# A change to a kernel

A Trainium2 kernel in Tile for eight cores. Each change is traced through the code before it is run; then its result is given, and at the end why.

## The inputs

From the reference program:

~~~python
kernel_name = 'mk_macaron_d2_jaxref_r8_9ac717'
~~~

The reference program's inputs, by name, type and shape, before any split over the cores:

~~~text
L0_attn_x: bfloat16 [1, 2048, 128]
L0_attn_Wq: bfloat16 [128, 128]
L0_attn_bq: bfloat16 [128]
L0_attn_Wk: bfloat16 [128, 128]
L0_attn_bk: bfloat16 [128]
L0_attn_Wv: bfloat16 [128, 128]
L0_attn_bv: bfloat16 [128]
L0_attn_Wo: bfloat16 [128, 128]
L0_attn_bo: bfloat16 [128]
L0_attn_qk_scale: bfloat16 [1, 1, 1, 1]
L0_ffn_gate_W: bfloat16 [8, 128]
L0_ffn_expert_W: bfloat16 [8, 128, 128]
L0_ffn_out_W: bfloat16 [128, 128]
L1_attn_Wqkv: bfloat16 [384, 128]
L1_attn_bqkv: bfloat16 [384]
L1_attn_Wout: bfloat16 [128, 128]
L1_attn_bout: bfloat16 [128]
L1_ffn_group_centroids: bfloat16 [8, 128]
L1_ffn_expert_centroids: bfloat16 [32, 128]
L1_ffn_bias: bfloat16 [32]
L1_ffn_wg: bfloat16 [32, 128, 256]
L1_ffn_wu: bfloat16 [32, 128, 256]
L1_ffn_wd: bfloat16 [32, 256, 128]
L1_ffn_sg: bfloat16 [128, 256]
L1_ffn_su: bfloat16 [128, 256]
L1_ffn_sd: bfloat16 [256, 128]
~~~

## The kernel

This version passes the check below. Lines that stand in the diff are not repeated here, as marked.

~~~python
import contextlib
import ml_dtypes
import numpy as np
from concourse import bass, mybir
F32 = mybir.dt.float32
BF = mybir.dt.bfloat16
ACT = mybir.ActivationFunctionType
ALU = mybir.AluOpType
# ... lines 9 to 15 stand in the diff
    p = np.arange(128)
    ident = np.eye(128, dtype=np.float32)
    tri = (p[:, None] < p[None, :]).astype(np.float32)
# ... lines 19 to 25 stand in the diff
        for h in range(2):
            pos = (h * 1024 + r * 128 + p).astype(np.float32)
# ... lines 28 to 42 stand in the diff
        ptp = es.enter_context(tc.sbuf_pool(name="ptp", bufs=6))
        sp = es.enter_context(tc.psum_pool(name="sp", bufs=2))
        op = es.enter_context(tc.psum_pool(name="op", bufs=1))
        gp = es.enter_context(tc.psum_pool(name="gp", bufs=2))
        yp = es.enter_context(tc.psum_pool(name="yp", bufs=1))
        def ct(shape, dt, name):
# ... lines 49 to 56 stand in the diff
        S.dma_start(out=cbt[:], in_=cb_d[:, :])
        identb, tri, onesb, hmaskb = cbt[:, 0:128], cbt[:, 128:256], cbt[:, 256:384], cbt[:, 384:392]
        ow = ct([128, 128], BF, "ow")
        S.dma_start(out=ow[:], in_=ins["L0_ffn_out_W"][:, :])
        ew = ct([128, 2, 128], BF, "ew")
        S.dma_start(out=ew[:], in_=ins["L0_ffn_expert_W"][0:2, :, :].rearrange("e h d -> h e d"))
        gw = ct([8, 128], BF, "gw")
        S.dma_start(out=gw[:], in_=ins["L0_ffn_gate_W"][:, :])
        wqkv0 = ct([128, 3, 128], BF, "wqkv0")
        for i, n in enumerate(["Wq", "Wk", "Wv"]):
            nc.sync.dma_start(out=wqkv0[:, i, :], in_=ins["L0_attn_" + n][:, :])
        brow0 = ct([1, 3, 128], BF, "brow0")
        for i, n in enumerate(["bq", "bk", "bv"]):
# ... lines 70 to 77 stand in the diff
        nc.sync.dma_start(out=bo_row[:, 0, :], in_=ins["L0_attn_bo"].rearrange("(o n) -> o n", o=1))
        nc.sync.dma_start(out=bo_row[:, 1, :], in_=ins["L1_attn_bout"].rearrange("(o n) -> o n", o=1))
        cen = ct([40, 128], BF, "cen")
        nc.sync.dma_start(out=cen[0:8, :], in_=ins["L1_ffn_group_centroids"][:, :])
        nc.sync.dma_start(out=cen[8:40, :], in_=ins["L1_ffn_expert_centroids"][:, :])
        eb_row = ct([1, 32], BF, "eb_row")
        nc.sync.dma_start(out=eb_row[:], in_=ins["L1_ffn_bias"].rearrange("(o n) -> o n", o=1))
        w1 = ct([128, 3, 128], BF, "w1")
        nc.sync.dma_start(out=w1[:], in_=ins["L1_attn_Wqkv"].rearrange("(s p) i -> p s i", p=128))
        brow1 = ct([1, 3, 128], BF, "brow1")
        nc.sync.dma_start(out=brow1[:], in_=ins["L1_attn_bqkv"].rearrange("(o s n) -> o s n", o=1, s=3))
        wo1 = ct([128, 128], BF, "wo1")
        nc.sync.dma_start(out=wo1[:], in_=ins["L1_attn_Wout"][:, :])
        sgw = ct([128, 256], BF, "sgw")
        suw = ct([128, 256], BF, "suw")
        sdw = ct([128, 2, 128], BF, "sdw")
        nc.sync.dma_start(out=sgw[:], in_=ins["L1_ffn_sg"][:, :])
        nc.sync.dma_start(out=suw[:], in_=ins["L1_ffn_su"][:, :])
        nc.sync.dma_start(out=sdw[:], in_=ins["L1_ffn_sd"].rearrange("(p c) d -> p c d", c=2))
        wgt = ct([128, 32, 256], BF, "wgt")
        wut = ct([128, 32, 256], BF, "wut")
        wdt = ct([128, 32, 2, 128], BF, "wdt")
        for q in range(4):
            e = slice(q * 8, q * 8 + 8)
            nc.sync.dma_start(out=wgt[:, e, :], in_=ins["L1_ffn_wg"][e].rearrange("e d h -> d e h"))
            nc.sync.dma_start(out=wut[:, e, :], in_=ins["L1_ffn_wu"][e].rearrange("e d h -> d e h"))
            nc.sync.dma_start(out=wdt[:, e, :, :], in_=ins["L1_ffn_wd"][e].rearrange("e (p c) d -> p e c d", c=2))
        mhalf = ct([128, 1], F32, "mhalf")
        G.memset(mhalf[:], -0.5)
        onesf = ct([1, 128], F32, "onesf")
        G.memset(onesf[:], 1.0)
        xs = [ct([128, 128], F32, "x%d" % h) for h in range(2)]
        for h in range(2):
# ... lines 111 to 118 stand in the diff
        wo1T = ct([128, 128], BF, "wo1T")
        cenT = ct([128, 40], F32, "cenT")
# ... lines 121 to 138 stand in the diff
            ps = pt_([128, 128], dt, "lnps")
            T.transpose(ps[:], xl[:], identf[:] if need_f32 else identb)
            xtb = wt([128, 128], BF, "xtb%d" % need_f32)
            xtf = rn = None
            if need_f32:
                xtf = wt([128, 128], F32, "xtf")
                V.tensor_copy(xtf[:], ps[:])
            V.tensor_copy(xtb[:], ps[:])
            if need_norm:
                n2 = wt([128, 1], F32, "n2")
                V.tensor_tensor(out=n2[:], in0=rs[:], in1=rs[:], op=ALU.mult)
                V.scalar_tensor_tensor(out=n2[:], in0=mv[:, 1:2], scalar=128.0, in1=n2[:], op0=ALU.mult, op1=ALU.mult)
                rn = wt([128, 1], F32, "rn")
                G.tensor_tensor(out=rn[:], in0=n2[:], in1=mhalf[:], op=ALU.pow)
                V.tensor_scalar_min(rn[:], rn[:], 1e12)
            return xtb, xtf, rn
        def ffn0(h):
            x = xs[h]
            xtb, xtf, _ = layernorm(x, True)
            yield
            lg = pt_([128, 8], F32, "lg")
            T.matmul(lg[:], lhsT=xtf[:], rhs=gwT[:], start=True, stop=True)
            o = pt_([128, 2, 128], F32, "ffo")
            T.matmul(o[:], lhsT=xtb[:], rhs=Amat[:], start=True, stop=True)
            mx = wt([128, 1], F32, "mx")
            V.tensor_reduce(out=mx[:], in_=lg[:], axis=AX.X, op=ALU.max, negate=True)
            ex = wt([128, 8], F32, "ex")
            S.activation(ex[:], lg[:], ACT.Exp, bias=mx[:])
            yield
            sm = wt([128, 1], F32, "sm")
            V.tensor_reduce(out=sm[:], in_=ex[:], axis=AX.X, op=ALU.add)
            V.reciprocal(sm[:], sm[:])
            gt = wt([128, 8], F32, "gt")
            V.tensor_scalar(out=gt[:], in0=ex[:], scalar1=sm[:], scalar2=0.3, op0=ALU.mult, op1=ALU.is_gt)
            cn = wt([128, 2], F32, "cn")
            V.tensor_reduce(out=cn[:, 1:2], in_=gt[:], axis=AX.X, op=ALU.add)
            V.tensor_scalar(out=cn[:, 0:1], in0=cn[:, 1:2], scalar1=-1.0, scalar2=8.0, op0=ALU.mult, op1=ALU.add)
            cs = wt([128, 2], F32, "cs")
            V.scalar_tensor_tensor(out=cs[:], in0=ex[:, 0:2], scalar=sm[:], in1=cn[:], op0=ALU.mult, op1=ALU.mult)
            for e in range(2):
                V.scalar_tensor_tensor(out=x[:], in0=o[:, e, :], scalar=cs[:, e:e + 1], in1=x[:], op0=ALU.mult, op1=ALU.add)
            yield
        def qkv(l, h):
            x = xs[h]
            xtb, _, _ = layernorm(x, False)
            G.tensor_tensor(out=x[:], in0=x[:], in1=biasb[l][:], op=ALU.add)
            yield
# ... lines 186 to 192 stand in the diff
            if l == 0:
                sq = wt([128, 256], F32, "sq")
                S.activation(sq[:], pq[:, 0:2, :].rearrange("p s d -> p (s d)"), ACT.Square)
                nr = wt([128, 32], F32, "nr")
                V.tensor_reduce(out=nr[:], in_=sq[:].rearrange("p (h d) -> p h d", d=8), axis=AX.X, op=ALU.add)
                S.activation(nr[:], nr[:], ACT.Sqrt)
                V.tensor_scalar_add(nr[:], nr[:], 1e-6)
                V.reciprocal(nr[:], nr[:])
                V.tensor_scalar_mul(nr[:, 0:16], nr[:, 0:16], qsb[:])
                V.tensor_tensor(out=qn3, in0=qk3, in1=nr[:].unsqueeze(2).to_broadcast([128, 32, 8]), op=ALU.mult)
            else:
                t1 = wt([128, 32, 8], F32, "t1")
                V.tensor_tensor(out=t1[:], in0=qk3, in1=per[:, h * 8:h * 8 + 8].unsqueeze(1).to_broadcast([128, 32, 8]), op=ALU.mult)
                t2 = wt([128, 32, 8], F32, "t2")
                for u in range(2):
# ... lines 208 to 233 stand in the diff
            scale = 1.0 if l == 0 else float(1.0 / np.sqrt(np.float32(8)))
            if kh == 0:
                oaccs[l, qh] = op.tile([128, 512], F32, name="oacc%d%d" % (l, qh), tag="oacc")
            oacc = oaccs[l, qh]
            pts = {}
            def av(r):
                for jp in range(2):
# ... lines 241 to 254 stand in the diff
                            lhsT=kvas[l][kh][64 * a:64 * a + 64, r, 0:128],
                            rhs=qms[l][qh][64 * a:64 * a + 64, 4 * ip:4 * ip + 4, :],
                            start=True, stop=True,
                        )
                    pt = ptp.tile([128, 2, 512], BF, name="pt", tag="pt")
                    S.activation(pt[:], st[:], ACT.Exp, scale=scale)
                    pts[r, ip] = pt
                    if ip == 1 and r > 0:
                        av(r - 1)
                    yield
            av(7)
        def post(l, h):
            x = xs[h]
            osb = wt([128, 2, 2, 128], F32, "osb")
            V.tensor_copy(osb[:].rearrange("p a b c -> p (a b c)"), oaccs[l, h][:])
            yield
            ot = pt_([128, 2, 2, 4, 32], F32, "ot")
            for jp in range(2):
                for hf in range(2):
                    T.transpose(ot[:, jp, hf, :, :], osb[:, jp, hf, :], identf[:])
            rc = wt([128, 2, 2, 4], F32, "rc")
            V.reciprocal(rc[:], ot[:, :, :, :, 16])
            at = wt([128, 128], BF, "at")
            av = at[:].rearrange("p (i j f d) -> p f j i d", i=4, j=2, f=2, d=8)
            for hf in range(2):
                V.tensor_tensor(
                    out=av[:, hf], in0=ot[:, :, hf, :, hf * 8:hf * 8 + 8],
                    in1=rc[:, :, hf, :].unsqueeze(3).to_broadcast([128, 2, 4, 8]), op=ALU.mult)
            yield
            pT = pt_([128, 128], BF, "atT_")
            T.transpose(pT[:], at[:], identb)
            atT = wt([128, 128], BF, "atT")
            V.tensor_copy(atT[:], pT[:])
            po = pt_([128, 128], F32, "po")
# ... lines 289 to 308 stand in the diff
            V.tensor_tensor(out=msv, in0=msv, in1=gm[:].unsqueeze(2).to_broadcast([128, 8, 4]), op=ALU.mult)
            V.tensor_tensor(out=msv, in0=msv, in1=pen[:].unsqueeze(2).to_broadcast([128, 8, 4]), op=ALU.add)
            yield
            e8 = wt([128, 8], F32, "e8")
# ... lines 313 to 418 stand in the diff
            V.tensor_copy(ob[:], xs[h][:])
            oall = ct([128, 8, 128], BF, "oall%d" % h)
            with tc.collective(replica_groups=CORES, shared_outs=[oall[:]], sems=1) as cc:
                (recv,) = cc.sems
                cc.remote_dma_broadcast_einops(oall[:], ob[:], remote_sem=recv, repeat="R p f -> S p R f")
                cc.wait_inc(recv, 16, acquire=[oall[:]])
            nc.sync.dma_start(
                out=outs[0][0, h * 1024:(h + 1) * 1024, :].rearrange("(r p) d -> p r d", p=128), in_=oall[:])
            yield
        def prep0():
            pw = pt_([128, 128], BF, "pw")
            T.transpose(pw[:], ow[:], identb)
            owT = wt([128, 128], BF, "owT")
            V.tensor_copy(owT[:], pw[:])
            pw = pt_([128, 8], BF, "pwg")
            T.transpose(pw[:], gw[:], identb[0:8, 0:8])
            V.tensor_copy(gwT[:], pw[:])
            pA = pt_([128, 2, 128], F32, "pA")
            for e in range(2):
                T.matmul(pA[:, e, :], lhsT=ew[:, e, :], rhs=owT[:], start=True, stop=True)
            S.mul(Amat[:], pA[:], 0.5)
        def prep_qs():
            qsf = wt([1, 1], F32, "qsf")
            V.tensor_copy(qsf[:], qsc[:])
            pqs = pt_([128, 1], F32, "pqs")
            T.matmul(pqs[:], lhsT=onesf[0:1, :], rhs=qsf[:], start=True, stop=True)
            V.tensor_copy(qsb[:], pqs[:])
        def bias_prep(l):
            bf_ = wt([1, 128], F32, "bof")
            V.tensor_copy(bf_[:], bo_row[:, l, :])
            pbb = pt_([128, 128], F32, "pbb")
# ... lines 450 to 457 stand in the diff
            V.tensor_tensor(out=cs_[:], in0=cf_[:], in1=cf_[:], op=ALU.mult)
            cn_ = wt([40, 1], F32, "cenn")
            V.tensor_reduce(out=cn_[:], in_=cs_[:], axis=AX.X, op=ALU.add)
            G.tensor_tensor(out=cn_[:], in0=cn_[:], in1=mhalf[0:40, 0:1], op=ALU.pow)
            V.tensor_scalar_min(cn_[:], cn_[:], 1e12)
            V.tensor_scalar_mul(cf_[:], cf_[:], cn_[:])
            yield
            pcn = pt_([128, 40], F32, "pcn")
            T.transpose(pcn[:], cf_[:], identf[0:40, 0:40])
            V.tensor_copy(cenT[:], pcn[:])
            ebf = wt([1, 32], F32, "ebf")
            V.tensor_copy(ebf[:], eb_row[:])
            peb = pt_([128, 32], F32, "peb")
            T.matmul(peb[:], lhsT=onesf[:], rhs=ebf[:], start=True, stop=True)
            V.tensor_copy(ebb[:], peb[:])
            yield
            pw1 = pt_([128, 3, 128], BF, "pw1")
            for i in range(3):
                T.transpose(pw1[:, i, :], w1[:, i, :], identb)
            V.tensor_copy(w1T[:], pw1[:])
            yield
            pw = pt_([128, 128], BF, "pw2")
            T.transpose(pw[:], wo1[:], identb)
            V.tensor_copy(wo1T[:], pw[:])
            bias_prep(1)
            yield
        def run(*gens):
            live = list(gens)
            while live:
                for g in list(live):
                    try:
                        next(g)
                    except StopIteration:
                        live.remove(g)
        def chain(*gens):
            for g in gens:
                yield from g
        def merge(main, side, ratio, lead=0):
            acc = 0.0
            for _ in range(lead):
                next(side, None)
            for _ in main:
                acc += ratio
                while acc >= 1.0:
                    acc -= 1.0
# ... lines 503 to 518 stand in the diff
~~~

## The check

Each version is built for the chip and then run in the instruction-level simulator with its race detector on. The run must end, and the outputs must be finite and agree with the reference within bounds. A version can fail by a data race, a semaphore race, a deadlock, NaN or inf, wrong values, a read of memory that it has not written, or a refusal by the build. The simulator fills memory that was never written with NaN and refuses most reads of bytes that still belong to an earlier tile. Tile gives a tile its slot at its first write; tiles of one tag take their slots in the order in which the code first writes them, while other ready work may be reordered; a deadlock over slots is found when the kernel is built.

## Change 1, to the kernel above

~~~diff
--- before.py
+++ after.py
@@ -9,7 +9,8 @@
 AX = mybir.AxisListType
 CORES = [list(range(8))]
 CAP = 320.0
-LATE = 8
+KV = 286
+NT = 8
 def input_shard_spec():
     return {}
 def _consts():
@@ -19,7 +20,7 @@
     hm = np.stack([(p // 8) % 8 == j for j in range(8)], 1).astype(np.float32)
     cb = np.concatenate([ident, tri, np.ones((128, 128), np.float32), hm], 1)
     inv = (1.0 / 10000.0 ** (np.arange(0, 8, 2, dtype=np.float32) / np.float32(8))).astype(np.float32)
-    per = np.zeros((8, 128, 40), np.float32)
+    per = np.zeros((8, 128, 32), np.float32)
     d = np.arange(8)
     sign = np.where(d < 4, -1.0, 1.0).astype(np.float32)
     for r in range(8):
@@ -28,15 +29,17 @@
             fr = pos[:, None] * inv[d % 4][None, :]
             per[r, :, h * 8:h * 8 + 8] = np.cos(fr)
             per[r, :, 16 + h * 8:24 + h * 8] = np.sin(fr) * sign[None, :]
-        per[r, :, 32:40] = (np.arange(8) < r).astype(np.float32)[None, :]
-    return cb, per
+    low = (np.arange(8)[None, :] < np.arange(8)[:, None]).astype(np.float32)
+    low = np.repeat(low[:, None, :, None], 128, 3)
+    return cb, per, low
 def kernel(tc, ins, outs):
     nc = tc.nc
     V, S, G, T = nc.vector, nc.scalar, nc.gpsimd, nc.tensor
     pid = nc.sync.partition_id()
-    cb_np, per_np = _consts()
+    cb_np, per_np, low_np = _consts()
     cb_d = nc.inline_tensor(cb_np.astype(ml_dtypes.bfloat16), name="cb_const")
     per_d = nc.inline_tensor(per_np, name="per_const")
+    low_d = nc.inline_tensor(low_np.astype(ml_dtypes.bfloat16), name="low_const")
     with contextlib.ExitStack() as es:
         cp = es.enter_context(tc.sbuf_pool(name="cp", bufs=1))
         wk = es.enter_context(tc.sbuf_pool(name="wk", bufs=2))
@@ -49,8 +52,23 @@
             return cp.tile(shape, dt, name=name, tag=name)
         def wt(shape, dt, name):
             return wk.tile(shape, dt, name=name, tag=name)
+        ctag = ["g"]
         def pt_(shape, dt, name):
-            return gp.tile(shape, dt, name=name, tag="g")
+            if ctag[0] == "g":
+                return gp.tile(shape, dt, name=name, tag="g")
+            return sps_(shape, dt, name)
+        def sps_(shape, dt, name):
+            n = int(np.prod(shape[1:]))
+            full = 2048 if dt == BF else 1024
+            t = sp.tile([128, full], dt, name=name, tag="sps")
+            v = t[0:shape[0], 0:n]
+            if len(shape) == 3:
+                v = v.rearrange("p (a b) -> p a b", b=shape[2])
+            elif len(shape) == 4:
+                v = v.rearrange("p (a b c) -> p a b c", b=shape[2], c=shape[3])
+            elif len(shape) == 5:
+                v = v.rearrange("p (a b c d) -> p a b c d", b=shape[2], c=shape[3], d=shape[4])
+            return v
         xin = ct([128, 2, 128], BF, "xin")
         nc.sync.dma_start(out=xin[:], in_=ins["L0_attn_x"].rearrange("b (h r p) d -> r p (b h) d", h=2, p=128)[bass.ds(pid, 1)].rearrange("r p h d -> (r p) h d"))
         cbt = ct([128, 392], BF, "cbt")
@@ -70,8 +88,10 @@
             nc.sync.dma_start(out=brow0[:, i, :], in_=ins["L0_attn_" + n].rearrange("(o n) -> o n", o=1))
         qsc = ct([1, 1], BF, "qsc")
         nc.sync.dma_start(out=qsc[:], in_=ins["L0_attn_qk_scale"].rearrange("a b c d -> (a b c) d"))
-        per = ct([128, 40], F32, "per")
+        per = ct([128, 32], F32, "per")
         nc.sync.dma_start(out=per[:], in_=per_d[bass.ds(pid, 1), :, :].rearrange("a p f -> (a p) f"))
+        low = ct([1, 8, 128], BF, "low")
+        nc.sync.dma_start(out=low[:], in_=low_d[bass.ds(pid, 1)].rearrange("a o r f -> (a o) r f"))
         wo0 = ct([128, 128], BF, "wo0")
         nc.sync.dma_start(out=wo0[:], in_=ins["L0_attn_Wo"][:, :])
         bo_row = ct([1, 2, 128], BF, "bo_row")
@@ -111,8 +131,10 @@
             V.tensor_copy(xs[h][:], xin[:, h, :])
         identf = ct([128, 128], F32, "identf")
         G.tensor_copy(identf[:], identb)
-        vps = [ct([128, 16, 8, 32], BF, "vp%d" % l) for l in range(2)]
-        G.memset(vps[0][:, :, :, 16:32], 1.0)
+        kvs = [[ct([128, KV], BF, "kv%d%d" % (l, h)) for h in range(2)] for l in range(2)]
+        for l in range(2):
+            for h in range(2):
+                G.memset(kvs[l][h][:, 128:KV], 1.0)
         gwT = ct([128, 8], F32, "gwT")
         Amat = ct([128, 2, 128], BF, "Amat")
         w1T = ct([128, 3, 128], BF, "w1T")
@@ -121,18 +143,16 @@
         ebb = ct([128, 32], F32, "ebb")
         biasb = [ct([128, 128], F32, "bias%d" % l) for l in range(2)]
         qsb = ct([128, 1], F32, "qsb")
-        totA = [ct([128, 32], F32, "totA%d" % l) for l in range(2)]
-        kvas = [[ct([128, 8, 256], BF, "kva%d%d" % (l, h)) for h in range(2)] for l in range(2)]
+        cntas = [[ct([1, 8, 32], BF, "cnta%d%d" % (l, h)) for h in range(2)] for l in range(2)]
+        kvas = [[ct([128, 8, KV], BF, "kva%d%d" % (l, h)) for h in range(2)] for l in range(2)]
         qms = [[ct([128, 8, 128], BF, "qm%d%d" % (l, h)) for h in range(2)] for l in range(2)]
         def layernorm(x, need_f32, need_norm=False):
             st = wt([128, 6], F32, "st")
             mv = wt([128, 2], F32, "mv")
             V.bn_stats(st[:], x[:])
             V.bn_aggr(mv[:], st[:])
-            ve = wt([128, 1], F32, "ve")
-            V.tensor_scalar_add(ve[:], mv[:, 1:2], 1e-5)
             rs = wt([128, 1], F32, "rs")
-            G.tensor_tensor(out=rs[:], in0=ve[:], in1=mhalf[:], op=ALU.pow)
+            G.tensor_scalar(out=rs[:], in0=mv[:, 1:2], scalar1=1e-5, scalar2=-0.5, op0=ALU.add, op1=ALU.pow)
             dt = F32 if need_f32 else BF
             xl = wt([128, 128], dt, "xl%d" % need_f32)
             V.tensor_scalar(out=xl[:], in0=x[:], scalar1=mv[:, 0:1], scalar2=rs[:], op0=ALU.subtract, op1=ALU.mult)
@@ -186,7 +206,7 @@
             pq = pt_([128, 3, 128], F32, "pq")
             T.matmul(pq[:], lhsT=xtb[:], rhs=(wqkv0 if l == 0 else w1T)[:], start=True, stop=False)
             T.matmul(pq[:], lhsT=onesb[0:1, :], rhs=(brow0 if l == 0 else brow1)[:], start=False, stop=True)
-            kv = wt([128, 256], BF, "kv")
+            kv = kvs[l][h]
             qn = wt([128, 2, 128], BF, "qn")
             qk3 = pq[:, 0:2, :].rearrange("p s (h d) -> p (s h) d", d=8)
             qn3 = qn[:].rearrange("p s (h d) -> p (s h) d", d=8)
@@ -208,26 +228,23 @@
                     V.tensor_tensor(out=t2[:, :, u * 4:u * 4 + 4], in0=qk3[:, :, (1 - u) * 4:(1 - u) * 4 + 4],
                                     in1=per[:, 16 + h * 8 + u * 4:16 + h * 8 + u * 4 + 4].unsqueeze(1).to_broadcast([128, 32, 4]), op=ALU.mult)
                 V.tensor_tensor(out=qn3, in0=t1[:], in1=t2[:], op=ALU.add)
-            S.copy(kv[:, 128:256], pq[:, 2, :])
+            S.copy(kv[:, 128:272].rearrange("p (k c) -> p k c", c=18)[:, :, 0:16], pq[:, 2, :].rearrange("p (k c) -> p k c", c=16))
             yield
             pT = pt_([128, 2, 128], BF, "qkT")
             T.transpose(pT[:, 1, :], qn[:, 1, :], identb)
             V.tensor_copy(kv[:, 0:128], pT[:, 1, :])
             T.transpose(pT[:, 0, :], qn[:, 0, :], identb)
-            V.tensor_tensor(out=qms[l][h][:], in0=pT[:, 0, :].unsqueeze(1).to_broadcast([128, 8, 128]),
-                            in1=hmaskb.unsqueeze(2).to_broadcast([128, 8, 128]), op=ALU.mult)
+            qT = wt([128, 128], BF, "qT")
+            V.tensor_copy(qT[:], pT[:, 0, :])
+            for ip in range(2):
+                V.tensor_tensor(out=qms[l][h][:, 4 * ip:4 * ip + 4, :], in0=qT[:].unsqueeze(1).to_broadcast([128, 4, 128]),
+                                in1=hmaskb[:, 4 * ip:4 * ip + 4].unsqueeze(2).to_broadcast([128, 4, 128]), op=ALU.mult)
             yield
             kva = kvas[l][h]
             with tc.collective(replica_groups=CORES, shared_outs=[kva[:]], sems=1) as cc:
                 (recv,) = cc.sems
                 cc.remote_dma_broadcast_einops(kva[:], kv[:], remote_sem=recv, repeat="R p f -> S p R f")
                 cc.wait_inc(recv, 16, acquire=[kva[:]])
-            yield
-            for r0, r1 in ((0, 2), (2, 8)):
-                V.tensor_copy(
-                    vps[l][:, h * 8 + r0:h * 8 + r1, :, 0:16],
-                    kva[:, r0:r1, 128:256].rearrange("p r (k c) -> p r k c", c=16),
-                )
             yield
         oaccs = {}
         def attn(l, qh, kh):
@@ -241,14 +258,14 @@
                     for i in range(4):
                         T.matmul(
                             oacc[32 * i:32 * i + 32, jp * 256:(jp + 1) * 256],
-                            lhsT=vps[l][:, kh * 8 + r, 2 * i + jp, :],
+                            lhsT=kvas[l][kh][:, r, 128 + 18 * (2 * i + jp):160 + 18 * (2 * i + jp)],
                             rhs=pts[r, i % 2][:, i // 2, jp * 256:(jp + 1) * 256],
                             start=(kh == 0 and r == 0 and jp == 0), stop=(kh == 1 and r == 7),
                             skip_group_check=True,
                         )
             for r in range(8):
                 for ip in range(2):
-                    st = sp.tile([128, 2, 512], F32, name="sps", tag="sps")
+                    st = sps_([128, 2, 512], F32, "st")
                     for a in range(2):
                         T.matmul(
                             st[:, a, :],
@@ -289,20 +306,19 @@
             T.matmul(po[:], lhsT=atT[:], rhs=(wo0 if l == 0 else wo1T)[:], start=True, stop=True)
             V.tensor_tensor(out=x[:], in0=po[:], in1=x[:], op=ALU.add)
             yield
-        def moe(l, h, silu):
+        routed = {}
+        def router(l, h):
             x = xs[h]
             xtb, xtf, rn = layernorm(x, True, True)
             yield
             raw = pt_([128, 40], F32, "raw")
             T.matmul(raw[:], lhsT=xtf[:], rhs=cenT[:], start=True, stop=True)
-            sc = wt([128, 40], F32, "sc")
-            V.tensor_copy(sc[:], raw[:])
             g8 = wt([128, 8], F32, "g8")
-            V.max(out=g8[:], in_=sc[:, 0:8])
+            V.max(out=g8[:], in_=raw[:, 0:8])
+            ms = wt([128, 32], F32, "ms")
+            V.scalar_tensor_tensor(out=ms[:], in0=raw[:, 8:40], scalar=rn[:], in1=ebb[:], op0=ALU.mult, op1=ALU.add)
             gm = wt([128, 8], F32, "gm")
-            V.tensor_scalar(out=gm[:], in0=sc[:, 0:8], scalar1=g8[:, 3:4], scalar2=None, op0=ALU.is_ge)
-            ms = wt([128, 32], F32, "ms")
-            V.scalar_tensor_tensor(out=ms[:], in0=sc[:, 8:40], scalar=rn[:], in1=ebb[:], op0=ALU.mult, op1=ALU.add)
+            V.tensor_scalar(out=gm[:], in0=raw[:, 0:8], scalar1=g8[:, 3:4], scalar2=None, op0=ALU.is_ge)
             pen = wt([128, 8], F32, "pen")
             V.tensor_scalar(out=pen[:], in0=gm[:], scalar1=1e9, scalar2=-1e9, op0=ALU.mult, op1=ALU.add)
             msv = ms[:].rearrange("p (g k) -> p g k", k=4)
@@ -313,106 +329,135 @@
             V.max(out=e8[:], in_=ms[:])
             M = wt([128, 32], BF, "M")
             V.tensor_scalar(out=M[:], in0=ms[:], scalar1=e8[:, 3:4], scalar2=None, op0=ALU.is_ge)
-            pc = pt_([128, 2, 32], F32, "pc")
-            T.matmul(pc[:, 0, :], lhsT=onesb, rhs=M[:], start=True, stop=True)
-            T.matmul(pc[:, 1, :], lhsT=tri, rhs=M[:], start=True, stop=True)
-            pcs = wt([128, 32], F32, "pcs")
-            cnt = wt([128, 32], BF, "cnt")
-            V.tensor_copy(cnt[:], pc[:, 0, :])
-            V.tensor_copy(pcs[:], pc[:, 1, :])
-            cnta = wt([128, 8, 32], BF, "cnta")
+            pc = pt_([1, 32], F32, "pc")
+            T.matmul(pc[:], lhsT=onesb[:, 0:1], rhs=M[:], start=True, stop=True)
+            cnt = wt([1, 32], BF, "cnt")
+            V.tensor_copy(cnt[:], pc[:])
+            cnta = cntas[l][h]
             with tc.collective(replica_groups=CORES, shared_outs=[cnta[:]], sems=1) as cc:
                 (recv,) = cc.sems
                 cc.remote_dma_broadcast_einops(cnta[:], cnt[:], remote_sem=recv, repeat="R p f -> S p R f")
                 cc.wait_inc(recv, 16, acquire=[cnta[:]])
+            routed[l, h] = (xtb, None)
             yield
             nm = wt([128, 1], F32, "nm")
-            V.tensor_scalar_mul(nm[:], e8[:, 0:1], -1.0)
+            V.tensor_scalar_mul(nm[:], e8[:, 0:1], -0.5)
+            tt = wt([128, 32], F32, "tt")
+            S.activation(tt[:], ms[:], ACT.Tanh, bias=nm[:], scale=0.5)
+            td = wt([128, 32], F32, "td")
+            V.tensor_scalar(out=td[:], in0=tt[:], scalar1=-1.0, scalar2=1.0, op0=ALU.mult, op1=ALU.add)
+            V.reciprocal(td[:], td[:])
             gx = wt([128, 32], F32, "gx")
-            S.activation(gx[:], ms[:], ACT.Exp, bias=nm[:])
+            V.scalar_tensor_tensor(out=gx[:], in0=tt[:], scalar=1.0, in1=td[:], op0=ALU.add, op1=ALU.mult)
             sm = wt([128, 1], F32, "gsm")
             V.tensor_tensor(out=gx[:], in0=gx[:], in1=M[:], op=ALU.mult)
             V.tensor_reduce(out=sm[:], in_=gx[:], axis=AX.X, op=ALU.add)
             V.reciprocal(sm[:], sm[:])
             V.tensor_scalar_mul(gx[:], gx[:], sm[:])
             yield
+            pos = pt_([128, 32], F32, "pos")
+            T.matmul(pos[:], lhsT=tri, rhs=M[:], start=True, stop=False)
+            if h == 1:
+                for r in range(8):
+                    T.matmul(pos[:], lhsT=onesb[0:1, :], rhs=cntas[l][0][:, r, :], start=False, stop=False)
+            for r in range(8):
+                T.matmul(pos[:], lhsT=low[:, r, :], rhs=cnta[:, r, :], start=False, stop=(r == 7))
+            gk = wt([128, 32], F32, "gk")
+            V.scalar_tensor_tensor(out=gk[:], in0=pos[:], scalar=CAP, in1=gx[:], op0=ALU.is_lt, op1=ALU.mult)
+            pg = pt_([32, 128], F32, "pg")
+            T.transpose(pg[:], gk[:], identf[:])
+            gT = wt([32, 128], BF, "gT")
+            V.tensor_copy(gT[:], pg[:])
+            routed[l, h] = (xtb, gT)
+            yield
+        def wg_(e):
+            return (sgw[:, :] if e < 0 else wgt[:, e, :]).rearrange("d (p c) -> d c p", c=2)
+        def wu_(e):
+            return (suw[:, :] if e < 0 else wut[:, e, :]).rearrange("d (p c) -> d c p", c=2)
+        def wd_(e):
+            return sdw if e < 0 else wdt[:, e]
+        moes = {}
+        def experts(l, h, ntanh):
+            x = xs[h]
+            xtb = routed[l, h][0]
             yT = yp.tile([128, 128], F32, name="yT", tag="yT")
-            gb = ct([128, 32, 128], BF, "gb")
-            xg = ct([128, 32, 128], BF, "xg")
-            hall = ct([128, LATE, 2, 128], BF, "hall")
-            def expert(e):
-                wg_ = (sgw[:, :] if e < 0 else wgt[:, e, :]).rearrange("d (p c) -> d c p", c=2)
-                wu_ = (suw[:, :] if e < 0 else wut[:, e, :]).rearrange("d (p c) -> d c p", c=2)
-                gu = pt_([128, 2, 2, 128], F32, "gu")
-                for c in range(2):
-                    T.matmul(gu[:, 0, c, :], lhsT=wg_[:, c, :], rhs=xtb[:], start=True, stop=True)
-                for c in range(2):
-                    T.matmul(gu[:, 1, c, :], lhsT=wu_[:, c, :], rhs=xtb[:] if e < LATE else xg[:, e, :], start=True, stop=True)
-                th = ptp.tile([128, 2, 128], BF, name="th", tag="th")
-                if 0 <= e < LATE:
-                    dst = hall[:, e]
+            xg = wt([128, 32, 128], BF, "xg")
+            order = list(range(-1, 32))
+            done_xg = [0]
+            pend = []
+            cnt = [0]
+            def need(e):
+                while done_xg[0] <= e:
+                    e0 = done_xg[0]
+                    pb = gp.tile([128, 4, 128], F32, name="pb", tag="g")
+                    for k in range(4):
+                        T.matmul(pb[:, k, :], lhsT=identb[0:32, e0 + k:e0 + k + 1].to_broadcast([32, 128]), rhs=routed[l, h][1][:], start=True, stop=True)
+                    V.tensor_tensor(out=xg[:, e0:e0 + 4, :], in0=pb[:], in1=xtb[:].unsqueeze(1).to_broadcast([128, 4, 128]), op=ALU.mult)
+                    done_xg[0] += 4
+            def flush(keep):
+                while len(pend) > keep:
+                    e, hs = pend.pop(0)
+                    for c in range(2):
+                        T.matmul(yT[:], lhsT=hs[:, c, :], rhs=wd_(e)[:, c, :], start=(cnt[0] == 0), stop=(cnt[0] == 65))
+                        cnt[0] += 1
+            def upart(es, a_, half):
+                for e in es:
+                    need(e)
+                u = gp.tile([128, 2, 2, 128], F32, name="u", tag="g")
+                for k, e in enumerate(es):
+                    for c in range(2):
+                        T.matmul(u[:, k, c, :], lhsT=wu_(e)[:, c, :], rhs=xtb[:] if e < 0 else xg[:, e, :], start=True, stop=True)
+                hs = ptp.tile([128, 2, 2, 128], BF, name="hs", tag="hs")
+                n = len(es)
+                if half:
+                    V.scalar_tensor_tensor(out=hs[:, 0:n], in0=a_, scalar=0.5, in1=u[:, 0:n], op0=ALU.mult, op1=ALU.mult)
                 else:
-                    dst = ptp.tile([128, 2, 128], BF, name="hs", tag="hs")[:]
-                if silu:
-                    S.activation(th[:], gu[:, 0], ACT.Silu)
-                    V.tensor_tensor(out=dst, in0=gu[:, 1], in1=th[:], op=ALU.mult)
-                else:
-                    S.activation(th[:], gu[:, 0], ACT.Tanh, scale=0.5)
-                    a_ = ptp.tile([128, 2, 128], BF, name="a_", tag="a_")
-                    V.scalar_tensor_tensor(out=a_[:], in0=th[:], scalar=1.0, in1=gu[:, 0], op0=ALU.add, op1=ALU.mult)
-                    V.tensor_tensor(out=dst, in0=gu[:, 1], in1=a_[:], op=ALU.mult)
-                return dst
-            def down(w, hs, first=False, last=False):
-                for c in range(2):
-                    T.matmul(yT[:], lhsT=w[:, c, :], rhs=hs[:, c, :], start=first and c == 0, stop=last and c == 1)
-            def gates():
-                bs = wt([128, 8, 32], F32, "bs")
-                bsum = wt([128, 32], F32, "bsum")
-                if h == 0:
-                    V.tensor_reduce(out=totA[l][:], in_=cnta[:].rearrange("p r e -> p e r"), axis=AX.X, op=ALU.add)
-                V.tensor_tensor(out=bs[:], in0=cnta[:], in1=per[:, 32:40].unsqueeze(2).to_broadcast([128, 8, 32]), op=ALU.mult)
-                V.tensor_reduce(out=bsum[:], in_=bs[:].rearrange("p r e -> p e r"), axis=AX.X, op=ALU.add)
-                if h == 1:
-                    V.tensor_tensor(out=bsum[:], in0=bsum[:], in1=totA[l][:], op=ALU.add)
-                V.tensor_tensor(out=bsum[:], in0=bsum[:], in1=pcs[:], op=ALU.add)
-                gk = wt([128, 32], F32, "gk")
-                V.scalar_tensor_tensor(out=gk[:], in0=bsum[:], scalar=CAP, in1=gx[:], op0=ALU.is_lt, op1=ALU.mult)
-                pg = pt_([32, 128], F32, "pg")
-                T.transpose(pg[:], gk[:], identf[:])
-                gT = wt([32, 128], BF, "gT")
-                V.tensor_copy(gT[:], pg[:])
-                grow = ct([1, 32, 128], BF, "grow")
-                nc.sync.dma_start(out=grow[:], in_=gT[:])
-                for q in (1, 2, 3, 0):
-                    e = slice(q * 8, q * 8 + 8)
-                    G.partition_broadcast(gb[:, e, :].rearrange("p e t -> p (e t)"), grow[:, e, :].rearrange("p e t -> p (e t)"))
-            def late(e0, n):
-                hg = ptp.tile([128, n, 2, 128], BF, name="hg", tag="hg")
-                V.tensor_tensor(out=hg[:], in0=hall[:, e0:e0 + n], in1=gb[:, e0:e0 + n, :].unsqueeze(2).to_broadcast([128, n, 2, 128]), op=ALU.mult)
-                for k in range(n):
-                    down(wdt[:, e0 + k], hg[:, k])
-            down(sdw, expert(-1), first=True)
-            yield
-            for e in range(LATE):
-                expert(e)
-                if e == 1:
-                    gates()
+                    V.tensor_tensor(out=hs[:, 0:n], in0=a_, in1=u[:, 0:n], op=ALU.mult)
+                for k, e in enumerate(es):
+                    pend.append((e, hs[:, k]))
+            for p in range(ntanh):
+                es = order[2 * p:2 * p + 2]
+                g = gp.tile([128, 2, 2, 128], F32, name="g", tag="g")
+                for k, e in enumerate(es):
+                    for c in range(2):
+                        T.matmul(g[:, k, c, :], lhsT=wg_(e)[:, c, :], rhs=xtb[:], start=True, stop=True)
+                th = ptp.tile([128, 2, 2, 128], BF, name="th", tag="th")
+                S.activation(th[:], g[:], ACT.Tanh, scale=0.5)
+                a_ = ptp.tile([128, 2, 2, 128], BF, name="a_", tag="a_")
+                V.scalar_tensor_tensor(out=a_[:], in0=th[:], scalar=1.0, in1=g[:], op0=ALU.add, op1=ALU.mult)
+                upart(es, a_[:], True)
+                flush(2)
                 yield
-            for q in (1, 2, 3):
-                e = slice(q * 8, q * 8 + 8)
-                V.tensor_tensor(out=xg[:, e, :], in0=gb[:, e, :], in1=xtb[:].unsqueeze(1).to_broadcast([128, 8, 128]), op=ALU.mult)
-                for e in range(q * 8, q * 8 + 8):
-                    hs = expert(e)
-                    down(wdt[:, e], hs, last=(e == 31))
+            moes[l, h] = True
+            rest = order[2 * ntanh:]
+            quads = [rest[0:1]] + [rest[i:i + 4] for i in range(1, len(rest), 4)]
+            sgs = {}
+            def gpart(q):
+                es = quads[q]
+                n = len(es)
+                g = sps_([128, 4, 2, 128], F32, "gq")
+                for k, e in enumerate(es):
+                    for c in range(2):
+                        T.matmul(g[:, k, c, :], lhsT=wg_(e)[:, c, :], rhs=xtb[:], start=True, stop=True)
+                sg = ptp.tile([128, 4, 2, 128], BF, name="sg", tag="sg")
+                S.activation(sg[:, 0:n], g[:, 0:n], ACT.Silu)
+                sgs[q] = sg
+            LA = 3
+            for q in range(min(LA, len(quads))):
+                gpart(q)
+                yield
+            while routed[l, h][1] is None:
+                yield
+            for q in range(len(quads)):
+                for k in range(0, len(quads[q]), 2):
+                    es = quads[q][k:k + 2]
+                    upart(es, sgs[q][:, k:k + len(es)], False)
+                    flush(2)
                     yield
-                if q < 3:
-                    late((q - 1) * 4, 4)
-                    yield
-            yS = wt([128, 128], F32, "yS")
-            V.tensor_scalar_mul(yS[:], yT[:], 0.5 if silu else 0.25)
-            py = pt_([128, 128], F32, "py")
-            T.transpose(py[:], yS[:], identf[:])
-            V.tensor_tensor(out=x[:], in0=x[:], in1=py[:], op=ALU.add)
+                if q + LA < len(quads):
+                    gpart(q + LA)
+            flush(0)
+            V.scalar_tensor_tensor(out=x[:], in0=yT[:], scalar=0.5, in1=x[:], op0=ALU.mult, op1=ALU.add)
             yield
         def out_half(h):
             ob = wt([128, 128], BF, "ob")
@@ -450,8 +495,6 @@
             T.matmul(pbb[:], lhsT=onesf[:], rhs=bf_[:], start=True, stop=True)
             V.tensor_copy(biasb[l][:], pbb[:])
         def prep1():
-            G.memset(vps[1][:, :, :, 16:32], 1.0)
-            yield
             cf_ = wt([40, 128], F32, "cenf")
             V.tensor_copy(cf_[:], cen[:])
             cs_ = wt([40, 128], F32, "cens")
@@ -503,16 +546,41 @@
                     next(side, None)
             for _ in side:
                 pass
+        def until(gen, cond):
+            for _ in gen:
+                if cond():
+                    return
+                yield
+        def tagged(gen, tag):
+            while True:
+                ctag[0] = tag
+                try:
+                    next(gen)
+                except StopIteration:
+                    ctag[0] = "g"
+                    return
+                ctag[0] = "g"
+                yield
         prep0()
         run(ffn0(0), ffn0(1))
         prep_qs()
         bias_prep(0)
         run(qkv(0, 0), qkv(0, 1))
         merge(chain(attn(0, 0, 0), attn(0, 0, 1)), prep1(), 0.3)
-        merge(chain(attn(0, 1, 0), attn(0, 1, 1)), chain(post(0, 0), ffn0(0), moe(0, 0, False), qkv(1, 0)), 1.8)
-        merge(attn(1, 0, 0), chain(post(0, 1), ffn0(1), moe(0, 1, False), qkv(1, 1)), 2.5)
+        mA = []
+        def sideA(l, pre, nt):
+            yield from pre
+            yield from router(l, 0)
+            m = experts(l, 0, nt)
+            mA.append(m)
+            yield from until(m, lambda: (l, 0) in moes)
+        merge(chain(attn(0, 1, 0), attn(0, 1, 1)), sideA(0, chain(post(0, 0), ffn0(0)), NT), 0.8)
+        run(mA.pop(), tagged(chain(post(0, 1), ffn0(1), router(0, 1)), "sps"))
+        run(tagged(qkv(1, 0), "sps"), experts(0, 1, 0))
+        merge(attn(1, 0, 0), qkv(1, 1), 0.5)
         for _ in attn(1, 0, 1):
             pass
-        merge(chain(attn(1, 1, 0), attn(1, 1, 1)), chain(post(1, 0), moe(1, 0, False), out_half(0)), 1.5)
-        for _ in chain(post(1, 1), moe(1, 1, True), out_half(1)):
+        merge(chain(attn(1, 1, 0), attn(1, 1, 1)), sideA(1, post(1, 0), NT), 0.8)
+        run(chain(mA.pop(), out_half(0)), tagged(chain(post(1, 1), router(1, 1)), "sps"))
+        for _ in chain(experts(1, 1, 0), out_half(1)):
             pass
~~~

### Trace

1. The hunks, in the diff's order.
- Constants: `LATE` goes; `KV = 286`, `NT = 8`; `per` shrinks to 32 columns; new `low` of shape [8,1,8,128].
- `ctag`, `pt_`, `sps_`: PSUM requests may go to tag "sps" (two slots of 4096 bytes).
- `low` tile [1,8,128] and its DMA.
- `vps` replaced by `kvs` [128,286] with a ones memset; `kvas` rows become 286 wide; `cntas` [1,8,32] in `cp`.
- `layernorm`: one GpSimd add-pow.
- `qkv`: V copied at stride 18; q goes through `qT`; `attn` takes weights from `kvas`.
- `router`: reads `raw` in PSUM, one-row counts, tanh softmax, `pos` accumulated on TensorE.
- `experts`: `xg` in `wk`; tags th, a_, hs, sg; `yT` laid out by token.
- Driver: `until`, `tagged`, new interleaving.

2. V layout. `kv[:, 128:272]` is viewed as 8 chunks of 18, of which columns 0:16 are written. Chunk 0 is 128..143, chunk 3 is 182..197, chunk 7 is 254..269. `G.memset(kvs[l][h][:, 128:KV], 1.0)` fills the rest up to 285, and `kv[:, 0:128]` comes from `pT`. The broadcast therefore reads no unwritten byte. The overlapping memset and copy share a tile, so Tile orders them.

3. Attention weights. The slice `128 + 18 * (2 * i + jp)` to `160 + ...` is 32 wide: head pair 0 reads 128..159, pair 7 reads 254..285. Does it pass row 286? The last index is 285, so no. Output row 16 is the ones column (the softmax sum), rows 0..15 are V, and rows 18..31 repeat the next chunk's values. `post` reads column 16 and `hf * 8:hf * 8 + 8` only, so those extra rows are finite and unused.

4. PSUM banks. sp 2×2 + op 1 + gp 2 + yp 1 = 8 banks. `sps_` gives 1024 fp32 or 2048 bf16, both 4096 bytes. The largest view, `gq` [128,4,2,128], is exactly 1024. Each matmul writes 128 columns, and k=0,1 fall in bank 0, k=2,3 in bank 1. Several `start=True` groups share a bank, but each is complete before the next begins; the Trainium skill's PSUM page says such a start clears bits and not data. `pq` is 1536 bytes at offset 0, inside one bank.

5. LayerNorm. `G.tensor_scalar(... scalar1=1e-5, scalar2=-0.5, op0=ALU.add, op1=ALU.pow)` reads `mv` and writes `rs`, both SBUF, so GpSimd's lack of PSUM access does not matter. The value is (var+1e-5)^-0.5.

6. Query mask. `qT` is written from PSUM, then two multiplies fill `qms` rows 0:4 and 4:8 from `hmaskb` 0:4 and 4:8. All eight are covered.

7. Router reads. `V.max(out=g8[:], in_=raw[:, 0:8])`, the scores and `gm` each take one PSUM tensor; `ebb`, `rn`, `g8` are SBUF. All three lie before the next yield, so `raw` is released there.

8. Counts. `pc` [1,32] is onesᵀM; values reach 128, exact in bf16. `cnt` [1,32] is broadcast to `cntas[l][h]` [1,8,32], a separate tile for each (l,h), and the wait acquires it. Does one partition alter the 16? The skill's DMA page says the issuing sequencer makes up the increments that unused engines do not post on HWDGE, and that SWDGE posts all 16. How the collective helper builds its remote DMA is not printed; nothing printed demands 128 partitions.

9. Positions. `tri` with M gives the count of earlier tokens in the block. `low[:, r, :]` for core c is 1 where r < c: for core 0 all zero, core 3 r=0..2, core 7 r=0..6. Half 1 also adds all eight rows of `cntas[l][0]`, whose router was emitted earlier. First matmul `start=True`, last `stop=(r == 7)`, one bank, a single group. The comparison `is_lt` CAP uses the same strict rank as `bsum` did. The `low` shape after `(a o) r f` is [1,8,128], matching the tile.

10. Softmax. With t = tanh((ms-max)/2), (1+t)/(1-t) = exp(ms-max). The maximum gives t=0, value 1. Penalised entries near -1e9 give t=-1, value 0/2=0. The denominator lies in 1..2, so no inf.

11. Gate broadcast. `identb[0:32, e0+k:e0+k+1].to_broadcast([32, 128])` is a basis column repeated, so pb[m,t] = gT[e,t]. Both operands start at partition 0. Is a step of zero on the stationary operand legal? The skill's TensorE page gives fast load a column step range of -1,023 to 1,024, which contains 0. `pb` fills 2048 bytes, a bank. `need(e)` fills fours: e=-1 none, e=0 fills 0..3, e=31 fills 28..31.

12. Expert algebra. Gating the up input equals gating the product, as up is linear without bias here. The tanh path: (th+1)·g·0.5·u = silu(g)·u. The Silu path gives the same directly. The final 0.5 matches the former 0.25 of the doubled form. `T.matmul(yT[:], lhsT=hs[:, c, :], rhs=wd_(e)[:, c, :])` gives [token,d], so the removed transpose is not needed.

13. Loop counts. With NT=8 the tanh pairs cover -1..14; rest is 15..31, quads sizes 1,4,4,4,4. With ntanh=0: 1 then eight fours, covering -1..31. 33 experts × 2 = 66 matmuls, so `cnt[0] == 65` is the last. `flush(2)` leaves at most two entries, and `flush(0)` ends it. `sg`: at most three live between steps, bufs 6.

14. Who sets gT first? `sideA` exhausts `router(l, 0)` before `experts`; `experts(0,1,0)` and `experts(1,1,0)` start after `run` has drained the matching router. No None reaches `need`. `until` returns after the first `gpart` yield; `mA` holds the generator, so it resumes.

15. Slots of tag `xtb1` (bufs 2). `router(0,0)`'s tile is still read while `ffn0(1)` and `router(0,1)` take two more. Can this lock? The copy into `router(0,1)`'s xtb can take the slot that `ffn0(1)`'s tile has left after its `o` matmul, so it need not wait for the last `xg` multiply; its `ps` keeps one sps slot until it is copied. By rounds: gpart 1, 2 at rounds 1, 2; gpart 3 at 4, gpart 4 at 6. The side generator takes three steps of `post`, three of `ffn0`, so its router layernorm comes at round 7, after the last gq. The outstanding readers need only `pb` slots of tag "g", which nothing blocked holds. No cycle.

16. Other tagged tiles. `ffn0`'s `o` holds an sps slot over yields, but its readers wait on VectorE and ScalarE work from `lg`, already written before it. A later gq waits for `o`, never the reverse. `qkv(1,0)`'s `pq` is read out in its own step. `experts(0,1)` follows the last `yT` read of half 0.

17. Space. vps 16 KiB, gb, xg, grow 8 KiB each and hall 4 KiB leave `cp`; `hg` leaves 12 KiB. Added: xg 16, sg 12, larger th/a_/hs 9, kvas and kvs about 4.6, low 2, cntas 2. The total does not grow.

18. Weighing. No fault is found. The riskiest new access is the 18-stride V window over 286 columns, closed by the memset to `KV` and the last index 285. Residual doubt: the single-partition broadcast and the zero-step stationary operand in unseen builder checks. A pass is forecast.

Verdict before the run: it passes the check (chance of passing: 82 in 100).

### Result

The version was refused by the build.

~~~text
AssertionError: tensor_scalar on nc.gpsimd: op0=add and op1=pow must each be one of bypass, add, subtract, mult, max, min, is_equal, is_gt, is_ge, is_le, is_lt, the Pool engine's TENSOR_SCALAR op set (neuron-cc: NCC_IXCG966 "Instruction engine check failed (Pool)"; a bit-vector op pair is a Vector-engine-only form there, NCC_IBIR766). not_equal and the bit-vector ops run on nc.vector.tensor_scalar; divide, pow, mod and abs_max on neither engine's tensor_scalar
~~~

## Trying a fix

The message says that a tensor_scalar on nc.gpsimd carries op0=add and op1=pow, and that pow is outside the Pool engine's TENSOR_SCALAR op set. The only printed tensor_scalar on `G` is `G.tensor_scalar(out=rs[:], in0=mv[:, 1:2], scalar1=1e-5, scalar2=-0.5, op0=ALU.add, op1=ALU.pow)` in `layernorm`. The change put it in place of an add on VectorE into `ve` and a `G.tensor_tensor` with pow against `mhalf`. Step 5 checked its value and its memories, not the op set. A repair has to supply the power without a tensor_scalar. Moving the line to VectorE would not do, since the message refuses pow on either engine's tensor_scalar. The two-instruction form stood in the passing kernel, and the printed `rn` and `cn_` powers use its tensor_tensor form, so they need no change.

~~~diff
--- before.py
+++ after.py
@@ -153,5 +153,7 @@
             V.bn_aggr(mv[:], st[:])
             rs = wt([128, 1], F32, "rs")
-            G.tensor_scalar(out=rs[:], in0=mv[:, 1:2], scalar1=1e-5, scalar2=-0.5, op0=ALU.add, op1=ALU.pow)
+            ve = wt([128, 1], F32, "ve")
+            V.tensor_scalar_add(ve[:], mv[:, 1:2], 1e-5)
+            G.tensor_tensor(out=rs[:], in0=ve[:], in1=mhalf[:], op=ALU.pow)
             dt = F32 if need_f32 else BF
             xl = wt([128, 128], dt, "xl%d" % need_f32)
~~~

The refused instruction is gone, and the pair that replaces it gives (var+1e-5)^-0.5 through forms that the passing kernel already used. The tile `ve` adds two slots of one fp32 column in `wk`, small beside the space that the change frees. `mhalf` is written before any layernorm. The build stopped early, so later lines are untested: the zero-step stationary operand, the one-partition broadcast, and slots of tags sps and g under the new interleaving. These weigh most. Chance of passing: 66 in 100.

The patched version passed the check.

The run confirms that the refused instruction was the only fault that this check finds: with it replaced, the rest of the change passes as printed; the patched version was not run on a chip. The patch cures the fault for the check. It gives up only the fusion in `layernorm`, so the `ve` tile and a second instruction are back. By the message's op set the add could also stay on GpSimd, a variant that no run tested.

## Why change 1 failed

The rule comes from the message: an op is admitted per engine and per instruction form, and `pow` is outside the set for `tensor_scalar` on GpSimd and VectorE alike. Before the change, `layernorm` was protected by its split: the add ran in `V.tensor_scalar_add`, and the power ran in `G.tensor_tensor` against `mhalf`, a form that the build accepts.

On a chip. The build refuses this version, so no program exists and nothing reaches a chip.

The trace in hindsight. Step 5 quoted the deciding line and stopped too early. What it states is true: it checked that `mv` and `rs` are in SBUF and that the formula is right, then closed. It assumed without checking that an op GpSimd takes in `tensor_tensor` is also taken in `tensor_scalar`.

The printed code gave a warning rather than the full rule: each `pow` that the passing kernel shows, the removed line of the diff included, is a `G.tensor_tensor` against `mhalf`, a tile filled with -0.5, while `tensor_scalar` is used for mult, add, subtract and comparisons. The step needed to record that `pow` in this form was new and unproven.

Step 18 placed the residual doubt on the one-partition broadcast and the zero-step stationary operand. Those lines also stand in the patched version, which passed, so neither was a fault for this check.

Step 8 left the 16 increments open: for a `repeat=` push each of the eight senders adds 2, which makes 16 whatever the partition count.

Two details of the trace are off without changing what it concluded. In step 3, head pair 7 has no next chunk, so its rows 18..31 are the ones that the memset left in columns 272..285. In step 17, the wider `kvas` rows add 1,920 bytes and the `kvs` tiles 2,288, about 4.1 KiB together and not 4.6.

To carry over. When a change puts an ALU op into another instruction form or on another engine, by a fusion or otherwise, check the op against what that form accepts on that engine; `pow` accepted in `tensor_tensor` does not carry over to `tensor_scalar`.
